# A change to a kernel

A Trainium2 kernel in raw Bass. Each change is traced through the code before it is run; then its result is given, and at the end why.

## The inputs

From the reference program:

~~~python
kernel_name = 'mk_adaln_d2_jaxref_r8_a68f01'
~~~

The reference program's inputs, by name, type and shape:

~~~text
L0_attn_embedded: float32 [1, 2048, 128]
L0_attn_Wq: float32 [128, 128]
L0_attn_bq: float32 [128]
L0_attn_Wk: float32 [128, 128]
L0_attn_bk: float32 [128]
L0_attn_Wv: float32 [128, 128]
L0_attn_bv: float32 [128]
L0_attn_gamma: float32 [128]
L0_attn_beta: float32 [128]
L0_ffn_ln1_w: float32 [128]
L0_ffn_ln2_w: float32 [128]
L0_ffn_wqkv: float32 [192, 128]
L0_ffn_wo: float32 [128, 128]
L0_ffn_gate_w: float32 [8, 128]
L0_ffn_w13: float32 [8, 512, 128]
L0_ffn_w2: float32 [8, 128, 256]
L0_c: float32 [1, 128]
L0_wmod: float32 [128, 768]
L1_attn_qw: float32 [128, 128]
L1_attn_kw: float32 [128, 128]
L1_attn_vw: float32 [128, 128]
L1_attn_ow: float32 [128, 128]
L1_ffn_wqkv: float32 [2, 128, 1536]
L1_ffn_q_scale: float32 [2, 64]
L1_ffn_k_scale: float32 [2, 64]
L1_ffn_wo: float32 [2, 512, 128]
L1_ffn_ln_g: float32 [2, 128]
L1_ffn_ln_b: float32 [2, 128]
L1_ffn_w1: float32 [2, 128, 682]
L1_ffn_b1: float32 [2, 682]
L1_ffn_w2: float32 [2, 341, 128]
L1_ffn_b2: float32 [2, 128]
L1_c: float32 [1, 128]
L1_wmod: float32 [128, 768]
~~~

## The kernel

This version passes the check below. Parts that the changes do not touch are left out, as marked.

~~~python
from contextlib import ExitStack
import concourse.bass as bass
from concourse import mybir
F32 = mybir.dt.float32
BF16 = mybir.dt.bfloat16
F32R = mybir.dt.float32r
I32 = mybir.dt.int32
ACT = mybir.ActivationFunctionType
ALU = mybir.AluOpType
AX = mybir.AxisListType
P = 128
S = 2048
NT = S // P
BANK = 512
NC = S // BANK
NH = 16
HD = P // NH
NPIECE = 3
HIGH = -4096
PROD = 4 * HD
ROWS = 2 * PROD
NG = 4
# ... lines 23 to 31 stand in the diff
LH, LD = 8, 64
INNER = LH * LD
NPAIR = LH // 2
WINDOW = 64
KEYS = P + WINDOW
HID = int(P * 4 * 2 / 3)
LN_EPS = 1e-5
NEG = -1e30
def chunk(c):
    return slice(c * BANK, (c + 1) * BANK)
def bank(psum, n, wide=1):
    return psum[:, n * BANK:(n + wide) * BANK]
# ... lines 44 to 92 left out
        stored = ctx.enter_context(nc.semaphore("stored"))
# ... lines 94 to 149 left out
def norm(nc, psum, name, src_T, out_T, averages, eps, scale, shift=None, add_to=None):
    centred = shift is not None
    centring, mean_rows, first_rows = averages[:, 0:P], averages[:, P:P + 32], averages[:, 2 * P:3 * P]
    with ExitStack() as ctx:
        sb = lambda n, s: ctx.enter_context(nc.sbuf_tensor(f"{name}_{n}", s, F32))
# ... lines 155 to 159 left out
        sem = lambda n: ctx.enter_context(nc.semaphore(f"{name}_{n}"))
# ... lines 161 to 197 left out
        def _(dve):
# ... lines 199 to 207 left out
            for c in range(NC):
                dve.wait_ge(spread_full, c + 1)
                to = (scaled if centred else out_T)[:, chunk(c)]
                nc.vector.scalar_tensor_tensor(to, centre[:, chunk(c)], scale, spread[c], ALU.mult, ALU.mult).then_inc(scaled_done, 1)
# ... lines 212 to 225 stand in the diff
        full_done = sem("full_done")
# ... lines 227 to 234 stand in the diff
        stores_before = lambda n: 16 * sum(2 if i else 1 for m, (c, i) in enumerate(work) if m < n and m % NB == n % NB)
        @block.tensor
        def _(pe):
            for n, (c, i) in enumerate(work):
                if n >= 2:
                    pe.wait_ge(raw_free, n - 1)
                m = nc.tensor.matmul(raw[n % 2][0][:, :], (wq, wk)[i], h_T[:, chunk(c)], start=True, stop=True)
# ... lines 242 to 253 stand in the diff
                dve.wait_ge(full_done if rope else raw_free, n + 1)
                if n >= NB:
                    dve.wait_ge(stored[n % NB], stores_before(n))
                nc.vector.tensor_scalar(piece[:, n % NB, 0, :].bitcast(I32), full[:, n % NB, :].bitcast(I32), HIGH, None,
                                        ALU.bitwise_and).then_inc(high_done, 1)
            for n, (c, i) in enumerate(work):
                to, ps = full[:, n % NB, :], raw[n % 2]
# ... lines 261 to 266 stand in the diff
                    dve.wait_ge(turn_done, n + 1)
                    dve.wait_ge(raw_free, n + 1)
                    nc.vector.tensor_tensor(to, to, turn[:, n % NB, :], ALU.add).then_inc(full_done, 1)
                elif bias:
                    nc.vector.tensor_scalar(to, ps[0][:, :], bias[i], None, ALU.add).then_inc(raw_free, 1)
                else:
# ... lines 273 to 304 stand in the diff
        back = [bank(psum, NC + c) for c in range(NC)]
        inv = ctx.enter_context(nc.sbuf_tensor(f"{name}_inv", [P, PART], F32))
        regrouped = ctx.enter_context(nc.sbuf_tensor(f"{name}_regrouped", [P, NH, P], F32)) if wo is None else None
        sem = lambda n: ctx.enter_context(nc.semaphore(f"{name}_{n}"))
# ... lines 309 to 356 left out
class Plan:
    def __init__(self, causal):
        self.causal = causal
        if causal:
# ... lines 361 to 406 stand in the diff
    with ExitStack() as ctx:
        sb = lambda n, s, d=F32: ctx.enter_context(nc.sbuf_tensor(f"{name}_{n}", s, d))
        sem = lambda n: ctx.enter_context(nc.semaphore(f"{name}_{n}"))
        q_rows = [sb(f"q_rows{b}", [P, 2, BANK]) for b in range(NQ)]
        probs = [sb(f"probs{b}", [P, 2, 2, BANK]) for b in range(NPROBS)]
        part_max = [sb(f"part_max{b}", [P, 16, 4]) for b in range(2)]
        neg_max = [sb(f"neg_max{b}", [P, 2, 8]) for b in range(2)]
        max_pieces = [sb(f"max_pieces{b}", [P, 2, 2, 8]) for b in range(2)]
        max_rows = [sb(f"max_rows{b}", [32, P]) for b in range(2)]
        z_sb = [sb(f"z_sb{b}", [P, BANK]) for b in range(2)]
        masked = [sb(f"masked{b}", [P, BANK], BF16) for b in range(NRING)] if causal else None
# ... lines 418 to 427 stand in the diff
        fill_set = sem("fill_set")
        rows_clear = sem("rows_clear")
        more_clear = sem("more_clear")
# ... lines 431 to 438 stand in the diff
        st_full = sem("st_full")
# ... lines 440 to 443 left out
        QIN, KIN, MIN_, ZOUT = 16 * 4, 16 * 4, 16 * 2, 16 * 6
# ... lines 445 to 449 left out
        def _(sp):
            def zero_max(u):
                for i in range(2):
# ... lines 453 to 465 stand in the diff
                    for a in range(2):
                        rows = slice(64 * i + 16 * a, 64 * i + 16 * a + 16)
                        piece = q_dram[a, c].rearrange("(g i d p) s -> g i d (p s)", g=NG, i=2, p=2)[g, i]
# ... lines 469 to 475 stand in the diff
                                 max_rows[u % 2][at:at + 16, :]).then_inc(m_in[u % NQ], 16)
            def store_z(u):
                g, c = units[u]
                sp.wait_ge(z_free, u + 1)
                for j in range(4):
                    h = 4 * g + j
                    sp.dma_start(z_T[h * HD:(h + 1) * HD, chunk(c)], z_sb[u % 2][32 * j:32 * j + HD, :]).then_inc(z_out[u % 2], 16)
# ... lines 483 to 491 stand in the diff
            sp.wait_ge(fill_set, 1)
            for u, (g, c) in enumerate(units):
                if u + 1 < NU:
# ... lines 495 to 508 stand in the diff
        @block.gpsimd
# ... lines 510 to 531 left out
        def _(dve):
            for i in range(2):
                spare = slice(64 * i + PROD, 64 * i + ROWS)
# ... lines 535 to 547 stand in the diff
            def high(u):
                dve.wait_ge(neg_done, u + 1)
                nc.vector.tensor_scalar(max_pieces[u % 2][:, :, 0, :].bitcast(I32), neg_max[u % 2][:, :, :].bitcast(I32), HIGH, None,
                                        ALU.bitwise_and).then_inc(high_done, 1)
            def low(u):
# ... lines 553 to 574 stand in the diff
                            negate(before)
                        if e == plan.done_at[before] + 1:
                            high(before)
                        if e == plan.done_at[before] + 2:
# ... lines 579 to 584 left out
        def _(act):
            for u in range(2):
                g, c = units[u]
                for i in range(2):
                    for a in range(2):
                        rows = slice(64 * i + 16 * a, 64 * i + 16 * a + 16)
                        piece = q_dram[a, c].rearrange("(g i d p) s -> g i d (p s)", g=NG, i=2, p=2)[g, i]
                        act.dma_start(q_rows[u][rows, :, :].rearrange("r p s -> r (p s)"),
                                      piece.unsqueeze(1).to_broadcast([HD, 2, 2 * BANK])).then_inc(q_in[u], 16)
            def take_z(u):
                act.wait_ge(pv_done, plan.first_step[u + 1])
# ... lines 596 to 607 stand in the diff
            take_z(NU - 1)
# ... lines 609 to 621 stand in the diff
                                pe.wait_ge(rows_clear, 4)
                            if u == 2:
# ... lines 624 to 652 stand in the diff
                u, kb = steps[s]
                at = plan.from_column(u, kb)
                first, last = kb == 0, kb == plan.blocks[u] - 1
                if s == 0:
                    pe.wait_ge(z_clear, 1)
                    pe.wait_ge(v_set, 1 if causal else 3)
                if first and u > 0:
                    pe.wait_ge(z_free, u)
                pe.wait_ge(st_free, 2 * s + 2)
                if plan.on_diagonal(u, kb):
                    pe.wait_ge(diag_done, 2 * diag_number[s] + 2)
                heads = [(j, 4 * units[u][0] + j, probs[s % NPROBS][:, j // 2, j % 2, :]) for j in range(4)]
                rows = lambda j: slice(32 * j, 32 * j + VW)
                middle = BANK if causal else min(BANK, max(0, kb - 4 * units[u][1]) * P)
                if middle < BANK:
                    for j, h, p in heads:
                        m = nc.tensor.matmul(z_ps[rows(j), middle:BANK], one_only[:, :], p[:, middle:BANK], start=first, stop=last,
                                             skip_group_check=True)
                if middle > at:
                    for j, h, p in heads:
                        m = nc.tensor.matmul(z_ps[rows(j), at:middle], v_aug[:, kb, h, :], p[:, at:middle], start=first, stop=last,
                                             skip_group_check=True)
                if not causal and plan.on_diagonal(u, kb):
                    n = diag_number[s] % 2
                    for j, h, p in heads:
# ... lines 678 to 694 stand in the diff
        sb = lambda n, d=F32: ctx.enter_context(nc.sbuf_tensor(f"route_{n}", [P, NT, NE], d))
        logits, is_top, order, taken, left = sb("logits"), sb("is_top"), sb("order"), [sb("first"), sb("second")], sb("left")
        share = sb("share")
        col = lambda n: ctx.enter_context(nc.sbuf_tensor(f"route_{n}", [P, NT], F32))
        top, best, gap, odds, total, w1, w2 = [col("top1"), col("top2")], col("best"), col("gap"), col("odds"), col("total"), col("w1"), col("w2")
# ... lines 700 to 704 left out
        step = ctx.enter_context(nc.semaphore("route_step"))
# ... lines 706 to 777 left out
        sb = lambda n, k: [ctx.enter_context(nc.sbuf_tensor(f"moe_{n}{b}", [P, BANK], F32)) for b in range(k)]
        silu, up, act_w = sb("silu", 2), sb("up", 2), sb("act_w", 4)
        total = sb("total", 1)[0]
        sem = lambda n: ctx.enter_context(nc.semaphore(f"moe_{n}"))
# ... lines 782 to 864 left out
        sb = lambda n, s: ctx.enter_context(nc.sbuf_tensor(f"{name}_{n}", s, F32))
        sem = lambda n: ctx.enter_context(nc.semaphore(f"{name}_{n}"))
# ... lines 867 to 876 left out
        k_sum, v_ps, spread = bank(psum, 4), bank(psum, 6), [bank(psum, 7), bank(psum, 3)]
# ... lines 878 to 892 left out
        v_full = sem("v_full")
        v_done = sem("v_done")
# ... lines 895 to 901 left out
        items = [(c, n) for c in range(NC) for n in range(N)]
# ... lines 903 to 1051 left out
        sb = lambda n, s, d=F32: ctx.enter_context(nc.sbuf_tensor(f"{name}_{n}", s, d))
        sem = lambda n: ctx.enter_context(nc.semaphore(f"{name}_{n}"))
# ... lines 1054 to 1056 left out
        scale = [sb(f"scale{b}", [P, LH]) for b in range(2)]
        neg_max = [sb(f"neg_max{b}", [P, LH]) for b in range(2)]
        bias = [sb(f"bias{b}", [P, LH]) for b in range(2)]
        den = [sb(f"den{b}", [P, LH]) for b in range(2)]
# ... lines 1061 to 1219 left out
            def maxima(t, b, u):
                if u == 0:
                    after(dve, exp_done, (t - 1) * 2)
                dve.wait_ge(score_full, t * 2 + u + 1)
                for half in range(2):
                    nc.vector.tensor_reduce(neg_max[b][:, 4 * u + half:4 * u + half + 3:2],
                                            score[2 * half + u][:, 0:2 * P].rearrange("p (h k) -> p h k", h=2),
                                            AX.X, ALU.max, negate=True).then_inc(max_done, 1)
                if u == 0:
                    dve.wait_ge(scale_in[b], 8 * (t - b) + 16)
                dve.wait_ge(max_done, t * 4 + 2 * u + 2)
                nc.vector.tensor_tensor(bias[b][:, heads_of(u)], neg_max[b][:, heads_of(u)], scale[b][:, heads_of(u)], ALU.mult).then_inc(bias_done, 1)
# ... lines 1232 to 1250 left out
    parts = [min(P, HID - n * P) for n in range(-(-HID // P))]
# ... lines 1252 to 1256 left out
        sem = lambda n: ctx.enter_context(nc.semaphore(f"{name}_{n}"))
# ... lines 1258 to 1303 left out
def clear_semaphores(nc, first):
    last = max(nc.released_uncleared_semaphores)
    with nc.Block() as block:
        @block.gpsimd
        def _(pool):
            pool.sem_clear(range(first, last + 1))
def forward(nc, a, out):
    with ExitStack() as ctx:
        sb = lambda n, s, d=F32: ctx.enter_context(nc.sbuf_tensor(n, s, d))
# ... lines 1313 to 1319 stand in the diff
        early = held(ctx, "averages", "masks", "cols")
        mod = sb("mod", [P, 2, 2, 3])
        gated = sb("gated", [P, 2])
        ident = sb("ident_sb", [P, P])[:, :]
        weights = sb("weights", [P, 4 * 1024])
        late = held(ctx, "pair_rows", "pair_spread", "bands", "w_up", "b_up", "w_down")
        attend = ctx.enter_context(ExitStack())
# ... lines 1327 to 1333 stand in the diff
        late["w13"] = weights[:, :].rearrange("p (e f) -> p e f", e=NE)
# ... lines 1335 to 1339 left out
        first_sem = nc.free_semaphores[0]
# ... lines 1341 to 1346 left out
        w0, w1, w2 = early["w_attn0"], early["w_attn1"], early["w_attn2"]
        averages, den_rows = full(early["averages"]), full(early["den_rows"])
        cols = {n: early["cols"][:, i:i + 1] for i, n in enumerate(COLS)}
        ident_bf, mask_max = early["masks"][:, :], early["mask_max"][:, :]
        shift_of = lambda l, i: mod[:, l, i, 0:1]
        scale_of = lambda l, i: mod[:, l, i, 1:2]
        gate_of = lambda l, i: mod[:, l, i, 2:3]
# ... lines 1354 to 1363 stand in the diff
        with ExitStack() as rope:
            angle = rope.enter_context(nc.sbuf_tensor("rope_sb", [P, 2, S], F32))
            rope_in = rope.enter_context(nc.semaphore("rope_in"))
            with nc.Block() as block:
                @block.sync
# ... lines 1369 to 1377 stand in the diff
        with nc.Block() as block:
# ... lines 1379 to 1386 left out
        with nc.Block() as block:
            @block.scalar
            def _(act):
# ... lines 1390 to 1397 stand in the diff
        clear_semaphores(nc, first_sem)
# ... lines 1399 to 1441 left out
    parts = np.arange(S // PART)
# ... lines 1443 to 1450 left out
    second = i >= LD
    c["pair_rows"] = np.where(second[:, None] == (i[None, 0:32] >= 16), 1, 0).astype(f32)
    c["pair_spread"] = ((i[:, None] % 32 == 0) & ~second[None, :] | (i[:, None] % 32 == 16) & second[None, :]).astype(f32)
    slot, query = np.arange(P)[None, :], i[:, None] % WINDOW
# ... lines 1455 to 1466 left out
    c["rope"] = np.ascontiguousarray(np.tile(np.stack([cos, sin], axis=1), (NH, 1, 1))[row_order()])
# ... lines 1468 to 1471 left out
    scale = (base[None, :].astype(np.float64) ** power[:, None]).astype(f32)
    scale = np.concatenate([scale, scale], axis=1).T
# ... lines 1474 to 1482 left out
    rows = row_order()
# ... lines 1484 to 1490 left out
    by_head = lambda w: w.reshape(P, HD, NH).transpose(0, 2, 1).reshape(P, P)
# ... lines 1492 to 1497 left out
    cols = lambda n: w[:, :, n * INNER:(n + 1) * INNER]
# ... lines 1499 to 1503 left out
    parts = -(-HID // P)
# ... lines 1505 to 1529 left out
~~~

## The check

Each version is built for the chip and then run in the instruction-level simulator with its race detector on. The run must end, and the outputs must be finite and agree with the reference within bounds. A version can fail by a data race, a semaphore race, a deadlock, NaN or inf, wrong values, a read of memory that it has not written, or a refusal by the build. The simulator fills memory that was never written with NaN and refuses most reads of bytes that still belong to an earlier tile.

## Change 1, to the kernel above

~~~diff
--- before.py
+++ after.py
@@ -23,9 +23,10 @@
 NQ = 4
 NK = 3
 NRING = 3
-BEHIND = 6
-SPARE = 10
-NPROBS = 3
+HEAD = 16
+NRISE = 2
+RISE = -1
+NPROBS = 2
 VW = HD + 1
 PART = S * NH // P
 NE, FF = 8, 256
@@ -212,14 +213,15 @@
                 if add_to is not None:
                     dve.wait_ge(scaled_done, c + 1)
                     nc.vector.scalar_tensor_tensor(add_to[:, chunk(c)], to, shift, add_to[:, chunk(c)], ALU.add, ALU.add)
-def project(nc, psum, name, h_T, wq, wk, wv, q_dram, k_dram, v_aug, bias=None, rope=None):
+def project(nc, psum, name, h_T, wq, wk, q_dram, k_dram, bias=None, rope=None):
     NB = 3
     with ExitStack() as ctx:
         raw = [[bank(psum, 2 * b + n) for n in range(2)] for b in range(2)]
-        v_ps = [bank(psum, 4 + b) for b in range(2)]
         sb = lambda n: ctx.enter_context(nc.sbuf_tensor(f"{name}_{n}", [P, NB, BANK], F32))
         full, turn = sb("full"), sb("turn")
         piece = ctx.enter_context(nc.sbuf_tensor(f"{name}_piece", [P, NB, 2, BANK], F32))
+        step = ctx.enter_context(nc.sbuf_tensor(f"{name}_step", [P, BANK], F32))
+        step_piece = ctx.enter_context(nc.sbuf_tensor(f"{name}_step_piece", [P, 2, BANK], F32))
         sem = lambda n: ctx.enter_context(nc.semaphore(f"{name}_{n}"))
         raw_full = sem("raw_full")
         raw_free = sem("raw_free")
@@ -227,8 +229,10 @@
         turn_done = sem("turn_done")
         high_done = sem("high_done")
         low_done = sem("low_done")
-        v_full = sem("v_full")
-        v_free = sem("v_free")
+        step_done = sem("step_done")
+        step_high = sem("step_high")
+        step_low = sem("step_low")
+        step_stored = sem("step_stored")
         stored = [sem(f"stored{b}") for b in range(NB)]
         block = ctx.enter_context(nc.Block())
         work = [(c, i) for c in range(NC) for i in (1, 0)]
@@ -242,12 +246,6 @@
                 if rope:
                     m = nc.tensor.matmul(raw[n % 2][1][:, :], rope[i], h_T[:, chunk(c)], start=True, stop=True)
                 m.then_inc(raw_full, 1)
-            for t in range(NT):
-                if t % 4 == 0 and t >= 8:
-                    pe.wait_ge(v_free, t // 4 - 1)
-                m = nc.tensor.matmul(v_ps[t // 4 % 2][:, t % 4 * P:(t % 4 + 1) * P], h_T[:, t * P:(t + 1) * P], wv, start=True, stop=True)
-                if t % 4 == 3:
-                    m.then_inc(v_full, 1)
         @block.vector
         def _(dve):
             def high(n):
@@ -261,6 +259,7 @@
                 dve.wait_ge(raw_full, n + 1)
                 if n >= NB:
                     dve.wait_ge(low_done, n - NB + 1)
+                    dve.wait_ge(step_done, 1)
                 if rope:
                     nc.vector.tensor_tensor(to, ps[0][:, :], rope[2][:, chunk(c)], ALU.mult).then_inc(turn_done, 1)
                     nc.vector.tensor_tensor(turn[:, n % NB, :], ps[1][:, :], rope[3][:, chunk(c)], ALU.mult).then_inc(raw_free, 1)
@@ -273,32 +272,38 @@
                     nc.vector.tensor_copy(to, ps[0][:, :]).then_inc(raw_free, 1)
                 if n >= 1:
                     high(n - 1)
+                if n == 2:
+                    dve.wait_ge(full_done if rope else raw_free, 3)
+                    nc.vector.tensor_tensor(step[:, :], full[:, 2, :], full[:, 0, :], ALU.subtract).then_inc(step_done, 1)
+                if n == 3:
+                    dve.wait_ge(step_done, 1)
+                    nc.vector.tensor_scalar(step_piece[:, 0, :].bitcast(I32), step[:, :].bitcast(I32), HIGH, None,
+                                            ALU.bitwise_and).then_inc(step_high, 1)
             high(len(work) - 1)
-            for c in range(NC):
-                dve.wait_ge(v_full, c + 1)
-                to = v_aug[:, 4 * c:4 * c + 4, :, 0:HD]
-                ps = v_ps[c % 2][:, :].rearrange("p (t h d) -> p t h d", t=4, d=HD)
-                if bias:
-                    by_head = bias[2][:, :].rearrange("p (h d) -> p h d", d=HD)
-                    nc.vector.tensor_tensor(to, ps, by_head.unsqueeze(1).to_broadcast([P, 4, NH, HD]), ALU.add).then_inc(v_free, 1)
-                else:
-                    nc.vector.tensor_copy(to, ps).then_inc(v_free, 1)
         @block.gpsimd
         def _(pool):
             for n in range(len(work)):
                 pool.wait_ge(high_done, n + 1)
                 nc.gpsimd.tensor_tensor(piece[:, n % NB, 1, :], full[:, n % NB, :], piece[:, n % NB, 0, :], ALU.subtract).then_inc(low_done, 1)
+                if n == 3:
+                    pool.wait_ge(step_high, 1)
+                    nc.gpsimd.tensor_tensor(step_piece[:, 1, :], step[:, :], step_piece[:, 0, :], ALU.subtract).then_inc(step_low, 1)
         @block.sync
         def _(sp):
             for n, (c, i) in enumerate(work):
                 sp.wait_ge(low_done, n + 1)
                 if i:
                     for p in range(2):
-                        sp.dma_start(k_dram[:, p, :, chunk(c)], piece[:, n % NB, p, :]).then_inc(stored[n % NB], 16)
+                        sp.dma_start(k_dram[:, p, :, chunk(c + 1)], piece[:, n % NB, p, :]).then_inc(stored[n % NB], 16)
                 else:
                     sp.dma_start(q_dram[:, c].rearrange("n p s -> p n s"), piece[:, n % NB, :, :]).then_inc(stored[n % NB], 16)
+                if n == 4:
+                    sp.wait_ge(step_low, 1)
+                    for p in range(2):
+                        sp.dma_start(k_dram[:, p, :, 0:BANK], step_piece[:, p, :]).then_inc(step_stored, 16)
             for b in range(NB):
                 sp.wait_ge(stored[b], stores_before(b + NB * len(work[b::NB])))
+            sp.wait_ge(step_stored, 32)
 def divide_by_sums(nc, psum, name, z_T, den, den_rows, x_T, ident, wo=None, gate=None):
     with ExitStack() as ctx:
         front = [bank(psum, c) for c in range(NC)]
@@ -361,46 +366,141 @@
             self.units = [(g, c) for c in reversed(range(NC)) for g in ((0, 1, 2, 3) if c % 2 else (3, 1, 2, 0))]
         else:
             self.units = [(g, c) for g in range(NG) for c in range(NC)]
+        self.blocks = [4 * (c + 1) if causal else NT for g, c in self.units]
+        self.steps = [(u, kb) for u in range(len(self.units)) for kb in range(self.blocks[u])]
+        self.first_step = [sum(self.blocks[:u]) for u in range(len(self.units) + 1)]
+        self.place_keys()
+        self.order_tiles()
+    def place_keys(self):
         self.k_loads = []
         self.k_of = []
         held = [None] * NK
         for u, (g, c) in enumerate(self.units):
+            if self.causal and u == len(self.units) - 1:
+                b = 1
+                free = max(v for v in range(u) if self.units[v][1] > 1 and self.k_of[v][0] == b)
+                self.k_loads.append((g, b, 0, BANK, BANK, free))
+                self.k_of.append((b, sum(load[1] == b for load in self.k_loads), 0))
+                continue
             if g not in held:
                 ahead = [h for h, _ in self.units[u:]]
                 b = max(range(NK), key=lambda b: (held[b] is None, ahead.index(held[b]) if held[b] in ahead else len(ahead), -b))
                 last_use = max((v for v in range(u) if self.units[v][0] == held[b]), default=None)
                 held[b] = g
-                self.k_loads.append((g, b, c + 1 if causal else NC, last_use))
+                chunks = c + 1 if self.causal else NC
+                first = 0 if chunks > 2 else BANK
+                if u == 0:
+                    first = 2 * BANK
+                self.k_loads.append((g, b, first, first, (chunks + 1) * BANK - first, last_use))
             b = held.index(g)
-            self.k_of.append((b, sum(load[1] == b for load in self.k_loads)))
-        self.blocks = [4 * (c + 1) if causal else NT for g, c in self.units]
-        self.steps = [(u, kb) for u in range(len(self.units)) for kb in range(self.blocks[u])]
-        self.first_step = [sum(self.blocks[:u]) for u in range(len(self.units) + 1)]
-        tiles = [[(u, qt, pr, kc, i) for qt in range(4) for pr in range(2) for kc in range(c + 1 if causal else NC) for i in range(2)]
-                 for u, (g, c) in enumerate(self.units)]
+            self.k_of.append((b, sum(load[1] == b for load in self.k_loads), BANK))
+    def order_tiles(self):
+        NU = len(self.units)
+        slots = []
+        head, body = self.slots_of(0, HEAD // 4, None)
+        opening = head + body
+        slots += [(0, slot, False) for slot in opening]
+        parts = [None] * (NU + 1)
+        heads = [HEAD // 4] * (NU + 1)
+        bodies = [None] * (NU + 1)
+        tiles_of = lambda u: 4 * self.blocks[u]
+        for u in range(1, NU):
+            more = HEAD if u + 1 < NU else 0
+            total = tiles_of(u) - HEAD + more
+            if total < 4 * self.blocks[u - 1] - HEAD or (total < 4 * self.blocks[u - 1] and more):
+                bodies[u] = round(self.blocks[u - 1] * (tiles_of(u) - HEAD) / total)
+                heads[u + 1] = self.blocks[u - 1] - bodies[u]
+        for u in range(1, NU):
+            parts[u] = self.slots_of(u, heads[u], bodies[u])
+        slots += [(1, slot, n == 1) for n, slot in enumerate(parts[1][0])]
+        start = len(slots)
+        for u in range(1, NU):
+            mine = [(u, slot, False) for slot in parts[u][1]]
+            if u + 1 < NU:
+                mine += [(u + 1, slot, n == 1) for n, slot in enumerate(parts[u + 1][0])]
+            mine += [(u, ([], []), False)] * (self.blocks[u - 1] - len(mine))
+            assert len(mine) == self.blocks[u - 1]
+            slots += mine
         self.stream = []
+        self.rises = []
+        self.based_on = {}
         self.turn_at = []
-        self.done_at = []
-        for u, mine in enumerate(tiles):
-            for n, tile in enumerate(mine):
-                if u > 0 and n == BEHIND:
+        after, before = [], []
+        pending = {}
+        for u, (first, second), turn in slots:
+            for tiles in (first, second):
+                if tiles is second and turn:
                     self.turn_at.append(len(self.stream))
                     self.stream.append((u - 1,))
-                self.stream.append(tile)
-            self.done_at.append(len(self.stream))
-        self.turn_at.append(len(self.stream))
-        self.stream.append((len(tiles) - 1,))
-        self.begun_at = [next(e for e, item in enumerate(self.stream) if item[0] == u and len(item) > 1) for u in range(len(tiles))]
-    def issued_by(self, u, share):
-        at = [min(len(self.stream), t + 1 + SPARE) for t in self.turn_at] + [len(self.stream)]
-        return at[u] + round((at[u + 1] - at[u]) * share)
+                for qt, pr, kc, i in tiles:
+                    if kc == RISE:
+                        pending[u, qt, pr, i] = len(self.rises)
+                        self.rises.append(len(self.stream))
+                    elif kc == 0 and (u, qt, pr, i) in pending:
+                        self.based_on[len(self.stream)] = pending[u, qt, pr, i]
+                    self.stream.append((u, qt, pr, kc, i))
+                (after if tiles is first else before).append(len(self.stream))
+        last = len(self.stream)
+        self.turn_at.append(last)
+        self.stream.append((NU - 1,))
+        raised = lambda counts: [n + (n == last and (m == 0 or counts[m - 1] == last)) for m, n in enumerate(counts)]
+        after, before = raised(after), raised(before)
+        at = lambda counts, n: counts[n] if n < len(counts) else len(self.stream)
+        self.opening = after[start]
+        self.before = [at(before, start + s) for s in range(len(self.steps))]
+        self.after = [at(after, start + s + 1) for s in range(len(self.steps))]
+        of = lambda u: [e for e, entry in enumerate(self.stream) if entry[0] == u and len(entry) > 1]
+        self.begun_at = [of(u)[0] for u in range(NU)]
+        self.done_at = [of(u)[-1] + 1 for u in range(NU)]
+        self.reduced = [sum(x not in self.rises for x in range(e + 1)) for e in range(len(self.stream))]
+        self.base_of = {n: e for e, n in self.based_on.items()}
+        self.bank = [(4, 5, 6, 0, 1, 2, 3)[e % 7] if e < self.opening else 4 + (e - self.opening) % NRING for e in range(len(self.stream))]
+        self.earlier = [max((x for x in range(e) if self.bank[x] == self.bank[e]), default=None) for e in range(len(self.stream))]
+        self.masked = [e for e, entry in enumerate(self.stream) if self.causal and len(entry) > 1 and entry[3] == self.units[entry[0]][1]]
+        self.last_in = [max(e for e in range(self.opening) if self.bank[e] == b) for b in range(4)]
+        self.beyond = next(e for e, entry in enumerate(self.stream) if len(entry) > 1 and entry[3] > 0)
+    def slots_of(self, u, heads, bodies):
+        c = self.units[u][1]
+        chunks = c + 1 if self.causal else NC
+        rows = [(r % 4, r // 4) for r in range(8)]
+        if u == 0:
+            tiles = [(*r, kc, i) for r in rows for kc in (RISE, 0) for i in range(2)]
+            tiles += [(*r, kc, i) for kc in range(2, chunks) for r in rows for i in range(2)]
+            tiles = [tiles[n:n + 4] for n in range(0, len(tiles), 4)]
+            return [(four[0:2], four[2:4]) for four in tiles[:heads]], [(four[0:2], four[2:4]) for four in tiles[heads:]]
+        if chunks > 2:
+            eights = 2 * chunks if bodies is None else HEAD // 8
+            upper, lower = ([(*r, kc, i) for r in rows for kc in range(chunks)] for i in range(2))
+            lower = [tile for tile in lower if tile[:2] not in rows[:eights] or tile[2] > 1]
+            slots = []
+            for n, r in enumerate(rows[:eights]):
+                a, d, f, h = upper[4 * n:4 * n + 4]
+                e, g = lower[2 * n:2 * n + 2]
+                slots += [([a, (*r, RISE, 1)], [(*r, 0, 1), d, e]), ([f, g], [h])]
+            rest = [tile for pair in zip(upper[4 * eights:], lower[2 * eights:]) for tile in pair]
+            return self.cut_ahead(slots, heads), slots[4:] + self.cut(rest, bodies or 0)
+        if chunks == 2:
+            tiles = [tile for r in rows for tile in ((*r, 1, 0), (*r, 0, 1), (*r, 0, 0), (*r, 1, 1))]
+        else:
+            tiles = [(*r, 0, i) for r in rows for i in range(2)]
+        left = len(tiles) - HEAD
+        return self.cut(tiles[:HEAD], heads), self.cut(tiles[HEAD:], left // 4 if bodies is None else bodies)
+    def cut_ahead(self, slots, heads):
+        tiles = [tile for slot in slots[:4] for part in slot for tile in part]
+        return slots[:4] if heads == 4 else self.cut(tiles, heads)
+    def cut(self, tiles, count):
+        slots = []
+        for n in range(count):
+            mine = tiles[len(tiles) * n // count:len(tiles) * (n + 1) // count]
+            slots.append((mine[:2], mine[2:]))
+        return slots
     def width(self, qt, c, kc):
         return (qt + 1) * P if self.causal and kc == c else BANK
     def from_column(self, u, kb):
         return max(0, kb - 4 * self.units[u][1]) * P if self.causal else 0
     def on_diagonal(self, u, kb):
         return kb // 4 == self.units[u][1]
-def attention(nc, psum, name, causal, scale, q_dram, k_dram, k_rows, v_aug, z_T, den, ident, mask=None):
+def attention(nc, psum, name, causal, scale, h_T, wv, bv, q_dram, k_dram, k_rows, v_aug, z_T, den, ident, mask=None):
     plan = Plan(causal)
     units, steps, stream = plan.units, plan.steps, plan.stream
     NU, NS = len(units), len(steps)
@@ -418,10 +518,13 @@
         diag = None if causal else [sb(f"diag{b}", [P, 2, 2, P]) for b in range(2)]
         one_only = None if causal else sb("one_only", [P, VW])
         zeros = sb("zeros", [16, P])
+        rise = [sb(f"rise{b}", [P, BANK]) for b in range(NRISE)]
         st = [bank(psum, 2 * pr, 2).rearrange("p (i q) -> p i q", i=2) for pr in range(2)]
-        ring = [bank(psum, 4 + b) for b in range(NRING)]
+        ring = [bank(psum, plan.bank[e]) for e in range(len(stream))]
         z_ps = bank(psum, 7)
+        v_ps = [bank(psum, c) for c in range(NC)]
         k_in = [sem(f"k_in{b}") for b in range(NK)]
+        k_begun = sem("k_begun")
         q_in = [sem(f"q_in{b}") for b in range(NQ)]
         m_in = [sem(f"m_in{b}") for b in range(NQ)]
         z_out = [sem(f"z_out{b}") for b in range(2)]
@@ -431,8 +534,12 @@
         zeros_in = [sem(f"zeros_in{b}") for b in range(NQ)]
         z_clear = sem("z_clear")
         v_set = sem("v_set")
+        v_full = sem("v_full")
+        v_done = sem("v_done")
         ring_full = sem("ring_full")
         ring_free = sem("ring_free")
+        rise_full = sem("rise_full")
+        parts_set = sem("parts_set")
         neg_done = sem("neg_done")
         high_done = sem("high_done")
         low_done = sem("low_done")
@@ -453,13 +560,14 @@
                     row = 64 * i + PROD
                     sp.dma_start(q_rows[u % NQ][row:row + 2, :, :].rearrange("n p s -> n (p s)"), zeros[:, :]).then_inc(zeros_in[u % NQ], 16)
             def load_k(n):
-                g, b, chunks, _ = plan.k_loads[n]
-                s = chunks * BANK
+                g, b, to, source, columns, _ = plan.k_loads[n]
+                load_k_part(g, b, to, source, columns, k_in[b])
+            def load_k_part(g, b, to, source, columns, landed):
                 for i in range(2):
                     for a in range(2):
                         rows = slice(64 * i + 16 * a, 64 * i + 16 * a + 16)
-                        sp.dma_start(k_rows[b][rows, :, 0:s],
-                                     k_dram.rearrange("(g i d) n p s -> g i (d n) p s", g=NG, i=2)[g, i, :, :, 0:s]).then_inc(k_in[b], 16)
+                        sp.dma_start(k_rows[b][rows, :, to:to + columns],
+                                     k_dram.rearrange("(g i d) n p s -> g i (d n) p s", g=NG, i=2)[g, i, :, :, source:source + columns]).then_inc(landed, 16)
             def load_q(u):
                 g, c = units[u]
                 for i in range(2):
@@ -469,7 +577,7 @@
                         sp.dma_start(q_rows[u % NQ][rows, :, :].rearrange("r p s -> r (p s)"),
                                      piece.unsqueeze(1).to_broadcast([HD, 2, 2 * BANK])).then_inc(q_in[u % NQ], 16)
             def put_max(u):
-                sp.wait_ge(ring_free, plan.turn_at[u] + 1)
+                sp.wait_ge(ring_free, plan.reduced[plan.turn_at[u]])
                 for i in range(2):
                     row, at = 64 * i + PROD, i * 16
                     sp.dma_start(q_rows[u % NQ][row:row + 2, :, :].rearrange("o p (t q) -> o (p t) q", q=P),
@@ -483,9 +591,10 @@
                 for a in range(2):
                     row = 4 * g * HD + 2 * c + a
                     sp.dma_start(den[row:row + 3 * HD + 1:HD, :], z_sb[u % 2][HD:HD + 97:32, a * PART:(a + 1) * PART]).then_inc(z_out[u % 2], 16)
+            load_k_part(plan.units[0][0], 0, 0, 0, 2 * BANK, k_begun)
             load_k(0)
+            load_k(1)
             load_q(2)
-            load_k(1)
             put_max(0)
             load_q(3)
             load_k(2)
@@ -495,14 +604,14 @@
                     put_max(u + 1)
                 if u > 0:
                     store_z(u - 1)
-                freed = [n for n, load in enumerate(plan.k_loads) if load[3] == u]
+                freed = [n for n, load in enumerate(plan.k_loads) if load[5] == u]
                 if u + NQ < NU or freed:
                     sp.wait_ge(st_full, 2 * plan.first_step[u + 1])
+                for n in freed:
+                    load_k(n)
                 if u + NQ < NU:
                     zero_max(u + NQ)
                     load_q(u + NQ)
-                for n in freed:
-                    load_k(n)
             store_z(NU - 1)
             for b in range(2):
                 sp.wait_ge(z_out[b], ZOUT * (NU // 2))
@@ -535,13 +644,24 @@
                 for b in range(2):
                     nc.vector.memset(q_rows[b][spare, :, :], 0.0).then_inc(rows_clear, 1)
             nc.vector.memset(zeros[:, :], 0.0).then_inc(fill_set, 1)
+            for u in range(2):
+                nc.vector.memset(part_max[u][:, :, :], NEG).then_inc(parts_set, 1)
             nc.vector.memset(z_ps[:, :], 0.0).then_inc(z_clear, 1)
             nc.vector.memset(v_aug[:, :, :, HD:HD + 1], 1.0).then_inc(v_set, 1)
             if not causal:
                 nc.vector.memset(one_only[:, 0:HD], 0.0).then_inc(v_set, 1)
                 nc.vector.memset(one_only[:, HD:HD + 1], 1.0).then_inc(v_set, 1)
+            for c in range(NC):
+                dve.wait_ge(v_full, c + 1)
+                to = v_aug[:, 4 * c:4 * c + 4, :, 0:HD]
+                ps = v_ps[c][:, :].rearrange("p (t h d) -> p t h d", t=4, d=HD)
+                if bv is not None:
+                    by_head = bv[:, :].rearrange("p (h d) -> p h d", d=HD)
+                    nc.vector.tensor_tensor(to, ps, by_head.unsqueeze(1).to_broadcast([P, 4, NH, HD]), ALU.add).then_inc(v_done, 1)
+                else:
+                    nc.vector.tensor_copy(to, ps).then_inc(v_done, 1)
             def negate(u):
-                dve.wait_ge(ring_free, plan.done_at[u])
+                dve.wait_ge(ring_free, plan.reduced[plan.done_at[u] - 1])
                 parts = units[u][1] + 1 if causal else NC
                 nc.vector.tensor_reduce(neg_max[u % 2][:, :, :].rearrange("p i x -> p (i x)"), part_max[u % 2][:, :, 0:parts],
                                         AX.X, ALU.max, negate=True).then_inc(neg_done, 1)
@@ -553,22 +673,38 @@
                 dve.wait_ge(high_done, u + 1)
                 nc.vector.tensor_tensor(max_pieces[u % 2][:, :, 1, :], neg_max[u % 2][:, :, :], max_pieces[u % 2][:, :, 0, :],
                                         ALU.subtract).then_inc(low_done, 1)
+                if u + 2 < NU:
+                    nc.vector.memset(part_max[u % 2][:, :, :], NEG).then_inc(parts_set, 1)
             for e, (u, *tile) in enumerate(stream):
-                dve.wait_ge(ring_full, e + 1)
-                if tile:
+                if e == plan.begun_at[u]:
+                    dve.wait_ge(parts_set, u + 1)
+                if e not in plan.rises:
+                    dve.wait_ge(ring_full, e + 1)
+                if e in plan.rises:
+                    pass
+                elif e in plan.based_on:
+                    qt, pr, kc, i = tile
+                    n = plan.based_on[e]
+                    dve.wait_ge(rise_full, n + 1)
+                    nc.vector.tensor_tensor_reduce(rise[n % NRISE][:, :], ring[e][:, :], rise[n % NRISE][:, :], 1.0, NEG,
+                                                   ALU.add, ALU.max, part_max[u % 2][:, (2 * i + pr) * 4 + qt, 0:1]).then_inc(ring_free, 1)
+                elif tile:
                     qt, pr, kc, i = tile
                     c = units[u][1]
                     w = plan.width(qt, c, kc)
                     column = part_max[u % 2][:, (2 * i + pr) * 4 + qt, kc:kc + 1]
                     if causal and kc == c:
-                        nc.vector.tensor_tensor_reduce(masked[e % NRING][:, 0:w], ring[e % NRING][:, 0:w], mask[:, BANK - w:BANK], 1.0, NEG,
+                        n = plan.masked.index(e)
+                        if n >= NRING:
+                            dve.wait_ge(ring_free, plan.reduced[plan.masked[n - NRING]])
+                        nc.vector.tensor_tensor_reduce(masked[n % NRING][:, 0:w], ring[e][:, 0:w], mask[:, BANK - w:BANK], 1.0, NEG,
                                                        ALU.add, ALU.max, column).then_inc(ring_free, 1)
                     else:
-                        nc.vector.tensor_reduce(column, ring[e % NRING][:, 0:w], AX.X, ALU.max).then_inc(ring_free, 1)
+                        nc.vector.tensor_reduce(column, ring[e][:, 0:w], AX.X, ALU.max).then_inc(ring_free, 1)
                 else:
                     if u >= 2:
                         dve.wait_ge(m_in[(u - 2) % NQ], MIN_ * ((u - 2) // NQ + 1))
-                    nc.vector.tensor_copy(max_rows[u % 2][:, :], ring[e % NRING][0:32, 0:P]).then_inc(ring_free, 1)
+                    nc.vector.tensor_copy(max_rows[u % 2][:, :], ring[e][0:32, 0:P]).then_inc(ring_free, 1)
                 for before in range(NU):
                     if before < NU - 1:
                         if e == plan.done_at[before]:
@@ -596,12 +732,24 @@
                 if u >= 2:
                     act.wait_ge(z_out[u % 2], ZOUT * (u // 2))
                 nc.scalar.activation(z_sb[u % 2][:, :], z_ps[:, :], ACT.Copy).then_inc(z_free, 1)
+            taken = [0]
+            def take_rises(count):
+                for n in range(taken[0], count):
+                    e = plan.rises[n]
+                    act.wait_ge(ring_full, e + 1)
+                    if n >= NRISE:
+                        act.wait_ge(ring_free, plan.reduced[plan.base_of[n - NRISE]])
+                    nc.scalar.activation(rise[n % NRISE][:, :], ring[e][:, :], ACT.Relu).then_inc(rise_full, 1)
+                taken[0] = max(taken[0], count)
+            take_rises(sum(e < plan.opening for e in plan.rises))
             for s, (u, kb) in enumerate(steps):
                 at = plan.from_column(u, kb)
                 if s >= NPROBS:
                     act.wait_ge(pv_done, s - NPROBS + 1)
-                if u > 0 and kb == 2:
+                if u > 0 and kb == 1:
                     take_z(u - 1)
+                if s > 0:
+                    take_rises(sum(e < plan.after[s - 1] for e in plan.rises))
                 for pr in range(2):
                     act.wait_ge(st_full, 2 * s + pr + 1)
                     nc.scalar.activation(probs[s % NPROBS][:, pr, :, at:BANK], st[pr][:, :, at:BANK], ACT.Exp, scale=scale).then_inc(st_free, 1)
@@ -609,13 +757,18 @@
         @block.tensor
         def _(pe):
             issued = [0]
+            def bank_free(e):
+                if e in plan.rises:
+                    pe.wait_ge(rise_full, plan.rises.index(e) + 1)
+                else:
+                    pe.wait_ge(ring_free, plan.reduced[e])
             def maxima(count):
                 for e in range(issued[0], count):
                     u, *tile = stream[e]
                     if tile:
                         qt, pr, kc, i = tile
                         g, c = units[u]
-                        b, nth = plan.k_of[u]
+                        b, nth, keys = plan.k_of[u]
                         if e == plan.begun_at[u]:
                             pe.wait_ge(q_in[u % NQ], QIN * (u // NQ + 1))
                             if u == 0:
@@ -624,29 +777,36 @@
                                 pe.wait_ge(more_clear, MORE)
                             if u >= NQ:
                                 pe.wait_ge(zeros_in[u % NQ], 32 * (u // NQ))
+                            if u == 0:
+                                pe.wait_ge(k_begun, KIN)
+                            else:
+                                pe.wait_ge(k_in[b], KIN * nth)
+                        if e == plan.beyond:
                             pe.wait_ge(k_in[b], KIN * nth)
-                        if e >= NRING:
-                            pe.wait_ge(ring_free, e - NRING + 1)
+                        if plan.earlier[e] is not None:
+                            bank_free(plan.earlier[e])
+                        elif plan.bank[e] < 4:
+                            pe.wait_ge(v_done, plan.bank[e] + 1)
                         w = plan.width(qt, c, kc)
                         rows = slice(64 * i, 64 * i + ROWS)
-                        nc.tensor.matmul(ring[e % NRING][:, 0:w], q_rows[u % NQ][rows, pr, qt * P:(qt + 1) * P].bitcast(F32R),
-                                         k_rows[b][rows, pr, kc * BANK:kc * BANK + w].bitcast(F32R), start=True, stop=True,
+                        nc.tensor.matmul(ring[e][:, 0:w], q_rows[u % NQ][rows, pr, qt * P:(qt + 1) * P].bitcast(F32R),
+                                         k_rows[b][rows, pr, keys + kc * BANK:keys + kc * BANK + w].bitcast(F32R), start=True, stop=True,
                                          skip_group_check=True).then_inc(ring_full, 1)
                     else:
                         pe.wait_ge(low_done, u + 1)
-                        pe.wait_ge(ring_free, e - NRING + 1)
-                        nc.tensor.transpose(ring[e % NRING][0:32, 0:P], max_pieces[u % 2][:, :, :, :].rearrange("p i n x -> p (i n x)"),
+                        bank_free(plan.earlier[e])
+                        nc.tensor.transpose(ring[e][0:32, 0:P], max_pieces[u % 2][:, :, :, :].rearrange("p i n x -> p (i n x)"),
                                             ident).then_inc(ring_full, 1)
                 issued[0] = max(issued[0], count)
             def scores(s, pr):
                 u, kb = steps[s]
-                b = plan.k_of[u][0]
+                b, _, keys = plan.k_of[u]
                 at = plan.from_column(u, kb)
                 if s > 0:
                     pe.wait_ge(st_free, 2 * (s - 1) + pr + 1)
                 for i in range(2):
                     rows = slice(64 * i, 64 * i + ROWS)
-                    m = nc.tensor.matmul(st[pr][:, i, at:BANK], k_rows[b][rows, pr, kb * P:(kb + 1) * P].bitcast(F32R),
+                    m = nc.tensor.matmul(st[pr][:, i, at:BANK], k_rows[b][rows, pr, keys + kb * P:keys + (kb + 1) * P].bitcast(F32R),
                                          q_rows[u % NQ][rows, pr, at:BANK].bitcast(F32R), start=True, stop=True, skip_group_check=True)
                 m.then_inc(st_full, 1)
             def products(s):
@@ -678,17 +838,23 @@
                         m = nc.tensor.matmul(z_ps[32 * j:32 * j + HD, middle:middle + P], v_aug[:, kb, h, 0:HD], diag[n][:, j // 2, j % 2, :],
                                              start=False, stop=last, skip_group_check=True)
                 m.then_inc(pv_done, 1)
-            maxima(plan.issued_by(0, 0))
+            for t in range(NT):
+                m = nc.tensor.matmul(v_ps[t // 4][:, t % 4 * P:(t % 4 + 1) * P], h_T[:, t * P:(t + 1) * P], wv, start=True, stop=True,
+                                     skip_group_check=True)
+                if t % 4 == 3:
+                    m.then_inc(v_full, 1)
+            maxima(plan.opening)
+            for e in plan.last_in:
+                bank_free(e)
             for s, (u, kb) in enumerate(steps):
                 if kb == 0:
                     pe.wait_ge(m_in[u % NQ], MIN_ * (u // NQ + 1))
                 scores(s, 0)
                 scores(s, 1)
-                maxima(plan.issued_by(u, (kb + 0.5) / plan.blocks[u]))
-                if s >= 2:
-                    products(s - 2)
-                maxima(plan.issued_by(u, (kb + 1) / plan.blocks[u]))
-            products(NS - 2)
+                maxima(plan.before[s])
+                if s >= 1:
+                    products(s - 1)
+                maxima(plan.after[s])
             products(NS - 1)
 def router(nc, psum, h_T, gate_w, rank, ident, w_rows):
     with ExitStack() as ctx:
@@ -1313,7 +1479,7 @@
         x_T, h_T, u_T = (sb(n, [P, S])[:, :] for n in ("x_T", "h_T", "u_T"))
         psum = ctx.enter_context(nc.psum_tensor("psum", [P, 8 * BANK], F32))
         q_dram = nc.dram_tensor("q_pieces", [2, NC, P, BANK], F32, kind="Internal").ap()
-        k_dram = nc.dram_tensor("k_pieces", [P // 2, 2, 2, S], F32, kind="Internal").ap()
+        k_dram = nc.dram_tensor("k_pieces", [P // 2, 2, 2, BANK + S], F32, kind="Internal").ap()
         def held(scope, *names):
             return {n: scope.enter_context(nc.sbuf_tensor(f"{n}_sb", list(a[n].shape), a[n].dtype)) for n in names}
         full = lambda t: t[tuple(slice(None) for _ in t.shape)]
@@ -1327,7 +1493,7 @@
         z_T = u_T
         v_aug = attend.enter_context(nc.sbuf_tensor("v_aug", [P, NT, NH, VW], F32))
         den = attend.enter_context(nc.sbuf_tensor("den", [P, PART], F32))[:, :]
-        k_rows = [attend.enter_context(nc.sbuf_tensor(f"k_rows{b}", [P, 2, S], F32)) for b in range(NK)]
+        k_rows = [attend.enter_context(nc.sbuf_tensor(f"k_rows{b}", [P, 2, BANK + S], F32)) for b in range(NK)]
         early.update(held(attend, "den_rows", "mask_max", "wmods", "cs", "w_attn0", "bv0", "w_attn1", "w_attn2"))
         moe = ctx.enter_context(ExitStack())
         late.update(held(moe, "gate_w", "rank", "pick", "w2"))
@@ -1354,10 +1520,10 @@
         modulation(nc, psum, [(early["cs"][:, l:l + 1], early["wmods"][:, l, :]) for l in range(2)], mod,
                    cols["gamma"], cols["beta"], gated)
         norm(nc, psum, "ln0a", x_T, h_T, averages, LN_EPS, scale_of(0, 0), shift_of(0, 0))
-        project(nc, psum, "proj0", h_T, w0[:, 0, :], w0[:, 1, :], w0[:, 2, :], q_dram, k_dram, v_aug,
-                bias=(cols["bq"], cols["bk"], early["bv0"]))
-        attention(nc, psum, "att0", False, S ** -0.5, q_dram, k_dram, k_rows, v_aug, z_T, den, ident)
+        project(nc, psum, "proj0", h_T, w0[:, 0, :], w0[:, 1, :], q_dram, k_dram, bias=(cols["bq"], cols["bk"]))
+        attention(nc, psum, "att0", False, S ** -0.5, h_T, w0[:, 2, :], early["bv0"], q_dram, k_dram, k_rows, v_aug, z_T, den, ident)
         divide_by_sums(nc, psum, "com0", z_T, den, den_rows, h_T, ident)
+        clear_semaphores(nc, first_sem)
         norm(nc, psum, "ln0z", z_T, None, averages, LN_EPS, gated[:, 0:1], gated[:, 1:2], add_to=x_T)
         norm(nc, psum, "ln0b", x_T, h_T, averages, LN_EPS, scale_of(0, 1), shift_of(0, 1))
         norm(nc, psum, "rms1", h_T, u_T, averages, 1e-5, cols["ln1"])
@@ -1369,9 +1535,9 @@
                 def _(sp):
                     sp.dma_start(angle[:, :, :], a["rope"]).then_inc(rope_in, 16)
                     sp.wait_ge(rope_in, 16)
-            project(nc, psum, "proj1", u_T, w1[:, 0, :], w1[:, 1, :], w1[:, 2, :], q_dram, k_dram, v_aug,
+            project(nc, psum, "proj1", u_T, w1[:, 0, :], w1[:, 1, :], q_dram, k_dram,
                     rope=(w1[:, 3, :], w1[:, 4, :], angle[:, 0, :], angle[:, 1, :]))
-        attention(nc, psum, "att1", True, HD ** -0.5, q_dram, k_dram, k_rows, v_aug, z_T, den, ident, mask_max)
+        attention(nc, psum, "att1", True, HD ** -0.5, u_T, w1[:, 2, :], None, q_dram, k_dram, k_rows, v_aug, z_T, den, ident, mask_max)
         divide_by_sums(nc, psum, "com1", z_T, den, den_rows, h_T, ident, w1[:, 5, :], 1.0)
         clear_semaphores(nc, first_sem)
         norm(nc, psum, "rms2", h_T, u_T, averages, 1e-5, cols["ln2"])
@@ -1390,8 +1556,8 @@
                 for n, b in local.items():
                     act.dma_start(full(b), a[n]).then_inc(local_in, 16)
         norm(nc, psum, "ln1a", x_T, h_T, averages, LN_EPS, scale_of(1, 0), shift_of(1, 0))
-        project(nc, psum, "proj2", h_T, w2[:, 0, :], w2[:, 1, :], w2[:, 2, :], q_dram, k_dram, v_aug)
-        attention(nc, psum, "att2", True, P ** -0.5, q_dram, k_dram, k_rows, v_aug, z_T, den, ident, mask_max)
+        project(nc, psum, "proj2", h_T, w2[:, 0, :], w2[:, 1, :], q_dram, k_dram)
+        attention(nc, psum, "att2", True, P ** -0.5, h_T, w2[:, 2, :], None, q_dram, k_dram, k_rows, v_aug, z_T, den, ident, mask_max)
         divide_by_sums(nc, psum, "com2", z_T, den, den_rows, x_T, ident, w2[:, 3, :], gate_of(1, 0))
         norm(nc, psum, "ln1b", x_T, h_T, averages, LN_EPS, scale_of(1, 1), shift_of(1, 1))
         attend.close()
~~~

### Trace

1. The hunks, in order.
- Constants: `HEAD`, `NRISE`, `RISE` are new, and `NPROBS` goes 3 → 2.
- `project`: V projection (banks 4, 5, `v_full`, `v_free`) leaves. `step`, `step_piece` and four semaphores arrive. K goes to `chunk(c + 1)` of `k_dram` and the step to columns 0:512.
- `Plan`: new key placement, slot order, rises, `bank`, `earlier`, `reduced`.
- `attention` setup: `rise`, `v_ps` on banks 0-3, `k_begun`, `v_full`, `v_done`, `rise_full`, `parts_set`.
- SP: partial K loads, loads reordered, `put_max` waits on `reduced`.
- DVE: `part_max` memsets, V evacuation, rise-based reduction.
- ACT: `take_rises`, and `take_z` at `kb == 1`.
- PE: V matmuls, `bank_free`, products one step behind.
- `forward`: wider `k_dram` and `k_rows`, a clear after com0, call signatures.

2. Values. Is the max over chunk 1 lost? `work` is K0, Q0, K1, Q1..., so `full[:, 2, :] - full[:, 0, :]` is K1-K0. A rise tile reads `keys + kc * BANK` = 512-512 = 0, the step. Relu(q·(K1-K0)) + q·K0 = max(q·K0, q·K1). Column kc=1 of such a row stays at the memset NEG. A small rounding in this maximum only moves the softmax shift, which is used alike in numerator and sum.

3. `project` buffers. The step is computed at n=2, after `full_done`/`raw_free` reaches 3. Slot 0 of `full` is next overwritten at n=3, behind `dve.wait_ge(step_done, 1)`. Pool's step subtraction follows its n=3 item. That needs `high_done` 4, which DVE issues in its n=4 trip after waiting, of Pool's counts, only for `low_done` 2. DVE's n=6 needs `low_done` 4, which Pool gives before waiting for `step_high`. SP waits `step_low`, then `step_stored` 32 at the end: 2 × 16. No cycle.

4. Key slots, causal. Groups 0, 1, 2 take slots 0, 1, 2. Unit 3 takes slot 0 (free after 0), unit 7 slot 0 (free after 4), unit 11 slot 0 (free after 8). Unit 15 puts chunk 0 in slot 1, columns 0:512, free after unit 5.
Could units 9 and 13, also in slot 1, read those columns? They have 2 and 1 chunks, no rises, and `keys` = 512. Only units 1 and 5 read slot 1's step, and SP waits `st_full` through unit 5.
Could the counts on `k_in[1]` mix? Slot 1 has two loads. The second is issued after unit 5's scores, long after PE passed 64 at unit 1. Units 9 and 13 wait for 64, already reached; unit 15 waits for 128.
Heads of unit v run during unit v-2. Frees 0, 4, 8, 5 for units 3, 7, 11, 15 all satisfy free ≤ v-3. Non-causal: unit 12, free after 3. Closed.

5. First load. `k_begun` covers columns 0:1024 with four DMAs, 64 = `KIN`. `load_k(0)` brings 1024:2560. Unit 0 first touches kc=2 at `beyond`, which waits `k_in`. Columns are disjoint. `load_k(1)` precedes `put_max(0)`, so unit 1's heads in the opening can run before turn 0.

6. Slot assertion, causal, with blocks 16, 12, 8, 4.
- u=1..3: 12+4 = 16.
- u=4: total 48 < 64, bodies round(10.67)=11, heads[5]=5, sum 16.
- u=5..7: 8+4.
- u=8: 6+6 = 12.
- u=9..11: 4+4.
- u=12: 0+8.
- u=13, 14: 0+4.
- u=15: padding 4.

Non-causal: 12+4, and 12+padding 4 at the end. Tile lists: with 4 chunks `upper` gives 4 and `lower` 2 per row. With 3 chunks and 6 eights, `upper` is 24 and `lower` 6+6 = 12, exactly consumed. With 2 eights the remainder is 16 and 16, so `zip` drops nothing.

7. Turn distance. `low(before)` is emitted after entry done_at+2 and must precede the turn. Entries between are 7 for ordinary 3- and 4-chunk heads, 6 for heads 4 of 2- and 1-chunk units, 5 for heads 5, 4 for heads 6 (2, then 2 of 3), and 4 for heads 8. All exceed 2. The final unit has done_at equal to turn_at; its special branch is in lines left out.

8. Rises and deadlock. A row pair issues a, R, 0, d, e, f, g, h. [a, R] goes in `after[s]`, [0, d, e] in `before[s+1]`. Tile e is three after R and reuses its bank: PE waits `rise_full`. ACT at step s+1 first waits `pv_done` ≥ s, issued by PE in step s before `after[s]`, then takes R. It needs nothing of PE's step s+1. `rise[n % 2]` is rewritten only after `ring_free` covers the base of n-2, which DVE reaches without later PE work. In the cut with 5 heads the second R is at index 9, and its bank's next user at 12 lies in the following slot's first half; still taken in time. In the opening ACT takes every rise before its loop, including the one in slot `start`. Closed.

9. Counts. DVE increments `ring_free` once per non-rise, matching `reduced`. ACT increments `rise_full` in rise order, matching `plan.rises.index(e) + 1`. `ring_full` counts every entry and comes only from PE, whose matmuls complete in program order by the Trainium skill's TensorE page.

10. PSUM. V fills banks 0-3; opening entries 3, 4, 5, 6 take banks 0, 1, 2, 3 and wait `v_done` 1..4. So all of `v_aug` is written before any product. `last_in` frees banks 0-3 before `scores`. Afterwards the ring is 4, 5, 6 and `z_ps` is 7. The PSUM page of the Trainium skill says collisions go by bank and quadrant: each reused ring bank passes through `ring_free`, `rise_full` or `v_done`.

11. DVE same-engine hazards. The vector page says the DRAIN does not make a read after write safe. `part_max` memset follows `low(u)`, whose chain waited `neg_done`; the next unit on that buffer waits `parts_set` u+3, and memsets 0, 1, 2... come in that order. begun_at[u+2] is at least 16 entries past done_at[u]. `masked` reuse waits its own earlier `ring_free`. The in-place `rise` output has the same elements as its input; only one input is PSUM.

12. NPROBS 2: Exp s waits `pv_done` s-1, so products(s-2), its buffer's last reader, are done. `take_z` at kb=1 waits the previous unit's products, issued at kb=0. PE's first product of the new unit waits `z_free`, which ACT gives before that step's Exp. No cycle.

13. Aliasing. att1 gets `u_T` as both V's input and `z_T`. `store_z(0)` follows `z_free`, behind `pv_done`, behind the V matmuls on PE. Closed.

14. Space: per partition attention grows 12 KiB in `k_rows` and 4 in `rise`, less 8 in `probs`; project with rope uses 30+16 KiB against about 46 for attention. The visible tensors lie near 190 KiB of 208, but some shapes are left out. The fill of spare `k_rows` rows over the wider range is also left out, as are the semaphores live at the new clear; the printed calls after com0 each open their own.

15. Weighing. No fault appears. The riskiest access is `rise`, written by ACT, rewritten in place by DVE, its bank reused by PE; `rise_full` and `act.wait_ge(ring_free, plan.reduced[plan.base_of[n - NRISE]])` close it. The residual risk is unseen allocation, the spare-row fill and the added clear. The forecast is that the version passes.

Verdict before the run: it passes the check (chance of passing: 80 in 100).

### Result

The version passed the check. It also gave the right result on a Trainium2 chip.

## Why change 1 passed

A near version failed with a data race:

~~~text
RaceCondition: Single-core race (core 0)
WRITE(att1_masked0) without proper synchronization with prior op WRITE(att1_masked0) which is DVE instruction #1299, but this WRITE is only synchronized with DVE instructions through #1295.
[cut]
~~~

From that version to this one:

~~~diff
--- before.py
+++ after.py
@@ -457,4 +457,5 @@
         self.bank = [(4, 5, 6, 0, 1, 2, 3)[e % 7] if e < self.opening else 4 + (e - self.opening) % NRING for e in range(len(self.stream))]
         self.earlier = [max((x for x in range(e) if self.bank[x] == self.bank[e]), default=None) for e in range(len(self.stream))]
+        self.masked = [e for e, entry in enumerate(self.stream) if self.causal and len(entry) > 1 and entry[3] == self.units[entry[0]][1]]
         self.last_in = [max(e for e in range(self.opening) if self.bank[e] == b) for b in range(4)]
         self.beyond = next(e for e, entry in enumerate(self.stream) if len(entry) > 1 and entry[3] > 0)
@@ -694,5 +695,8 @@
                     column = part_max[u % 2][:, (2 * i + pr) * 4 + qt, kc:kc + 1]
                     if causal and kc == c:
-                        nc.vector.tensor_tensor_reduce(masked[e % NRING][:, 0:w], ring[e][:, 0:w], mask[:, BANK - w:BANK], 1.0, NEG,
+                        n = plan.masked.index(e)
+                        if n >= NRING:
+                            dve.wait_ge(ring_free, plan.reduced[plan.masked[n - NRING]])
+                        nc.vector.tensor_tensor_reduce(masked[n % NRING][:, 0:w], ring[e][:, 0:w], mask[:, BANK - w:BANK], 1.0, NEG,
                                                        ALU.add, ALU.max, column).then_inc(ring_free, 1)
                     else:
@@ -1520,4 +1524,5 @@
         attention(nc, psum, "att0", False, S ** -0.5, h_T, w0[:, 2, :], early["bv0"], q_dram, k_dram, k_rows, v_aug, z_T, den, ident)
         divide_by_sums(nc, psum, "com0", z_T, den, den_rows, h_T, ident)
+        clear_semaphores(nc, first_sem)
         norm(nc, psum, "ln0z", z_T, None, averages, LN_EPS, gated[:, 0:1], gated[:, 1:2], add_to=x_T)
         norm(nc, psum, "ln0b", x_T, h_T, averages, LN_EPS, scale_of(0, 1), shift_of(0, 1))
~~~

The place most easily broken is the scratch output `masked`, a ring of `NRING` = 3 buffers that DVE writes and no printed line reads. Once PSUM banks came from `plan.bank`, which cycles over seven banks for the entries before `plan.opening`, `e % NRING` no longer tied a `masked` buffer to a bank there. The PE-side wait on `plan.earlier[e]` therefore stopped ordering the previous write of the same `masked` buffer.

This version numbers masked tiles by `plan.masked.index(e)` and, from the fourth on, issues `dve.wait_ge(ring_free, plan.reduced[plan.masked[n - NRING]])`. That count includes the increment of the tile that last wrote `masked[n % NRING]`.

The near version wrote `masked[e % NRING]` without that wait. Its message names two writes of `att1_masked0`: the earlier is DVE instruction #1299, while the later is synchronized only through #1295. The rule comes from the message: two DVE writes to the same bytes of one buffer need a wait or an explicit drain, and queue order does not count. The exact pair of tiles is not printed.

In the kernel before the change, bank and buffer both used `e % NRING`, so `pe.wait_ge(ring_free, e - NRING + 1)` and then `ring_full` carried the order. The near version also lacked `clear_semaphores` after com0; its message says nothing about that.

The trace in hindsight. The forecast was right. Step 11 decided it, with "`masked` reuse waits its own earlier `ring_free`", though it gave no reason why the bank waits no longer suffice, and step 15 ranked `rise` as riskiest instead.

The distances in step 7 hold on a recount. Five head slots cut the 16 tiles 3, 3, 3, 3, 4, so 3 + 2 = 5 stand before the turn; six cut them 2, 3, 3, 2, 3, 3, giving 2 + 2 = 4; eight give 2 + 2 = 4.

Steps 7 and 14 rested on left-out lines. The result settles allocation, the spare-row fill and the added clear.

To carry over. When a change separates the numbering of PSUM banks from that of an SBUF scratch ring on DVE, check that each rewrite of a scratch buffer is still ordered after the previous write, by a wait, direct or through another engine, or by an explicit drain, even if nothing reads it.
